# A change to a kernel

A Trainium2 kernel in raw Bass. Each change is traced through the code before it is run; then its result is given, and at the end why.

## The inputs

The reference program's inputs, by name, type and shape:

~~~text
x: float32 [4, 1024, 1024]
ctx_2048: float32 [4, 1024, 1024]
g_xattn: float32 [1]
g_ffn: float32 [1]
L0_xattn_Wq: float32 [1024, 1024]
L0_xattn_bq: float32 [1024]
L0_xattn_Wk: float32 [1024, 1024]
L0_xattn_bk: float32 [1024]
L0_xattn_Wv: float32 [1024, 1024]
L0_xattn_bv: float32 [1024]
L0_xattn_Wo: float32 [1024, 1024]
L0_xattn_bo: float32 [1024]
L0_ffn_w_gate: float32 [1024, 64]
L0_ffn_w_shared_up: float32 [1024, 512]
L0_ffn_w_shared_down: float32 [256, 1024]
L0_ffn_w_up: float32 [64, 1024, 256]
L0_ffn_w_down: float32 [64, 128, 1024]
~~~

## The kernel

This version passes the check below. Parts that the changes do not touch are left out, as marked.

~~~python
from contextlib import ExitStack
import concourse.bass as bass
from concourse import mybir
F32 = mybir.dt.float32
F16 = mybir.dt.float16
BF16 = mybir.dt.bfloat16
I32 = mybir.dt.int32
U32 = mybir.dt.uint32
ALU = mybir.AluOpType
ACT = mybir.ActivationFunctionType
AX_X = mybir.AxisListType.X
P = 128
N = 4096
D = 1024
H = 16
HD = D // H
KC = D // P
EPS = 1e-5
SCALE = 64.0
NEG = -1e30
BLK = 256
NBLK = N // BLK
TOK = P // H
QUAD = 4
PEELED = 3
NQ = BLK // (TOK * QUAD)
NT = N // P
E = 64
TOPK = 6
CAP = 512
TPE = CAP // P
HR = 128
HS = 256
class Step:
    def __init__(self, base, register=None, factor=0):
        self.base, self.register, self.factor = base, register, factor
    def plus(self, n):
        return Step(self.base + n, self.register, self.factor)
    def half(self):
        return Step(self.base // 2, self.register, self.factor // 2)
    def times(self, per, extra=0):
        n = self.base * per + extra
        return max(n, 0) if self.register is None else self.register * (self.factor * per) + n
# ... lines 44 to 51 left out
def work_after(n, proj):
    found = []
    for q, s in enumerate(SLOT if proj else ALONE):
        for stage, lag in (("weighted", 4 if proj else 5), ("turned", 3), ("values", 1), ("scores", 0)):
# ... lines 56 to 63 stand in the diff
        def ps(name, shape, dt=F32):
            return ctx.enter_context(nc.psum_tensor(name, shape, dt))
        def sem(name):
            return ctx.enter_context(nc.semaphore(name))
        wk_wv = [sb(f"wk_wv_{part}", [P, 2, KC, D], F16) for part in ("hi", "lo")]
        def weights(i):
            return [wq_wo[i][:], wk_wv[i][:, 0], wk_wv[i][:, 1]]
        w_hi, w_lo = weights(0), weights(1)
        bias = sb("bias", [P, 3 * KC], F32)
# ... lines 73 to 79 left out
        qk = [sb(f"qk_{part}", [P, 2, 2, P, H], F16) for part in ("hi", "lo")]
        whole = sb("whole", [P, WHOLE, 2, P], F32)
        probs = sb("probs", [P, 2, QUAD, P], F32)
        probs_t = [sb(f"probs_t_{part}", [P, 2, QUAD, P], F16) for part in ("hi", "lo")]
        values = [sb(f"values_{part}", [P, 2, QUAD, HD], F16) for part in ("hi", "lo")]
# ... lines 85 to 100 left out
        w_landed = [sem(f"w_landed{i}") for i in range(4)]
        wo_landed = [sem(f"wo_landed{i}") for i in range(4)]
        wo_hi_made = sem("wo_hi_made")
        wo_lo_made = sem("wo_lo_made")
        w_hi_made = sem("w_hi_made")
# ... lines 106 to 111 stand in the diff
        moments_made = sem("moments_made")
        veps_made = sem("veps_made")
        rstd_made = sem("rstd_made")
# ... lines 115 to 153 left out
        def steps(eng, first, step):
            first()
# ... lines 156 to 160 left out
                    step(Step(PEELED + r, j, 2), True, True, True)
            step(Step(NBLK - 1), True, True, False)
            step(Step(NBLK), False, True, False)
# ... lines 164 to 170 stand in the diff
                    sp.dma_start(x_in[:], x[bass.ds(b.times(BLK), BLK), :].rearrange("(a p) d -> p a d", p=P)
                                 ).then_inc(x_landed, 16)
                def load_ctx(b):
                    sp.wait_ge(ct_made, b.times(1))
                    sp.sem_inc(apart, 1)
                    sp.dma_start(c_in[:], ctx_t[:, bass.ds(b.times(BLK), BLK)].rearrange("(k p) t -> p k t", p=P)
                                 ).then_inc(c_landed, 16)
                def store(b):
                    sp.wait_ge(attn_kept, b.times(NQ, NQ))
                    sp.sem_inc(apart, 1)
                    par = b.base % 2
                    sp.dma_start(attn_dram[bass.ds(b.times(P), P), :],
# ... lines 183 to 188 stand in the diff
                        if m == KC - 1:
                            load_ctx(Step(0))
                        if m == CHUNKS // 2:
                            load_x(Step(1))
                def load_wo():
                    sp.wait_ge(x_turned, 2 * NBLK)
                    sp.wait_ge(ct_made, NBLK)
                    for m in range(KC):
                        sp.wait_ge(wo_lo_made, max(m - 3, 0))
                        sp.dma_start(stage_wo[m % 4], w_o[m * P:(m + 1) * P, :]).then_inc(wo_landed[m % 4], 16)
                def step(b, proj, attend, more):
                    if more:
                        if attend:
                            load_x(b.plus(1))
                        load_ctx(b.plus(1))
                    elif proj:
                        load_wo()
                    if attend:
                        store(b.plus(-1))
                steps(sp, first, step)
                for par in range(2):
# ... lines 210 to 215 stand in the diff
                by_token = mask[:].rearrange("p (t h) -> p t h", h=H)
                pool.affine_select(out=by_token, in_=by_token, compare_op=ALU.is_ge, fill=NEG, base=0,
                                   pattern=[[-H, TOK], [0, H]], channel_multiplier=1).then_inc(consts_made, 1)
                pool.wait_ge(consts_made, 3)
                pool.affine_select(out=by_token, in_=by_token, compare_op=ALU.is_ge, fill=NEG, base=H - 1,
                                   pattern=[[H, TOK], [0, H]], channel_multiplier=-1).then_inc(consts_made, 1)
                def deviation(b, t):
                    pool.wait_ge(moments_made, b.times(2, t + 1))
                    pool.sem_inc(apart, 1)
                    pool.tensor_scalar(veps[:, t:t + 1], moments[:, t, 1:2], EPS, None, ALU.add).then_inc(veps_made, 1)
                    pool.wait_ge(veps_made, b.times(2, t + 1))
                    pool.sem_inc(apart, 1)
                    pool.wait_ge(x_normed, b.times(2, t - 1))
                    pool.tensor_tensor(rstd[:, t:t + 1], veps[:, t:t + 1], power[:], ALU.pow).then_inc(rstd_made, 1)
                def split_ctx(b):
                    pool.wait_ge(ct_hi_made, b.times(1, 1))
                    pool.tensor_tensor(ct_lo[:], c_in[:], ct_hi[:], ALU.subtract).then_inc(ct_made, 1)
                def divide(a, q):
                    pool.wait_ge(rsum_made, a.times(NQ, q + 1))
                    pool.sem_inc(apart, 1)
                    pool.tensor_tensor(probs[:, q % 2], probs[:, q % 2],
                                       rsums[:, q % 2, :].unsqueeze(2).broadcast_to([P, QUAD, P]),
                                       ALU.mult).then_inc(probs_made, 1)
                def first():
                    for t in range(2):
                        deviation(Step(0), t)
                def step(b, proj, attend, more):
                    if proj:
                        split_ctx(b)
                    for n in range(CHUNKS):
                        if more and n in STATS:
                            deviation(b.plus(1), STATS.index(n))
                        if attend:
                            for stage, q in work_after(n - 1, proj):
                                if stage == "scores":
                                    divide(b.plus(-1), q)
                steps(pool, first, step)
            @block.scalar
            def _(act):
                def split_ctx(b):
                    act.wait_ge(c_landed, b.times(16, 16))
                    act.wait_ge(projected, b.times(CHUNKS))
                    act.activation(ct_hi[:], c_in[:], ACT.Copy).then_inc(ct_hi_made, 1)
                def split_w(m):
                    act.wait_ge(w_landed[m % 4], 16 * (m // 4 + 1))
                    act.activation(w_hi[m // KC][:, m % KC, :], stage_w[:, m % 4, :], ACT.Copy, scale=SCALE
                                   ).then_inc(w_hi_made, 1)
                def split_wo(m):
                    act.wait_ge(projected, (NBLK - 1) * CHUNKS + KC)
                    act.wait_ge(wo_landed[m % 4], 16 * (m // 4 + 1))
                    act.activation(wq_wo[0][:, m, :], stage_wo[m % 4], ACT.Copy, scale=SCALE).then_inc(wo_hi_made, 1)
                def turn(b, t):
                    act.wait_ge(x_turned, b.times(2, t + 1))
                    act.wait_ge(projected, b.times(CHUNKS, KC - CHUNKS))
                    act.activation(xt_hi[:, :, t * P:(t + 1) * P], turn_ps[:], ACT.Copy).then_inc(xt_hi_made, 1)
                def keep(b, n):
# ... lines 272 to 276 left out
                    for half in range(2):
                        last = act.activation(kept(b, n, half, 0),
                                              proj_ps[n % 2][0:HD, half * P:(half + 1) * P], ACT.Identity,
                                              bias=bias[0:HD, n:n + 1], scale=1.0 / SCALE)
                    last.then_inc(even_kept, 1)
                def split_qk(b, n):
# ... lines 283 to 286 left out
                    act.activation(part_of_qk(0, b, n), whole_chunk(n), ACT.Copy).then_inc(qk_hi_made, 1)
                def exps(a, q):
                    act.wait_ge(max_made, a.times(NQ, q + 1))
                    act.wait_ge(rsum_made, a.times(NQ, q - 1))
                    for g in range(QUAD):
                        last = act.activation(probs[:, q % 2, g, :], probs[:, q % 2, g, :], ACT.Exp,
                                              bias=neg_max[:, q % 2, g:g + 1],
                                              accum_out=sums[:, q % 2, g:g + 1])
                    last.then_inc(exp_made, 1)
                def keep_probs(a, q):
                    act.wait_ge(probs_turned, a.times(NQ, q + 1))
                    act.wait_ge(attn_made, a.times(NQ, q - 1))
                    act.activation(probs_t[0][:, q % 2], probs_ps[:], ACT.Copy).then_inc(probs_hi_kept, 1)
                def keep_values(a, q):
                    act.wait_ge(values_turned, a.times(NQ, q + 1))
# ... lines 302 to 307 stand in the diff
                            turn(Step(0), m // 4)
                    act.wait_ge(bias_landed, 16)
                def step(b, proj, attend, more):
# ... lines 311 to 331 left out
                steps(act, first, step)
            @block.vector
            def _(dve):
                def moment(b, t):
                    dve.wait_ge(x_landed, b.times(16, 16))
                    for half in range(2):
                        last = dve.bn_stats(stats[:, t, half, :], x_in[:, t, half * 512:(half + 1) * 512])
                    last.then_inc(stats_made, 1)
                    dve.wait_ge(stats_made, b.times(2, t + 1))
                    dve.wait_ge(x_normed, b.times(2, t - 1))
                    dve.sem_inc(apart, 1)
                    dve.bn_aggr(moments[:, t, :], stats[:, t]).then_inc(moments_made, 1)
                def norm(b, t):
                    dve.wait_ge(rstd_made, b.times(2, t + 1))
                    dve.tensor_scalar(x_in[:, t, :], x_in[:, t, :], moments[:, t, 0:1], rstd[:, t:t + 1],
                                      ALU.subtract, ALU.mult).then_inc(x_normed, 1)
                def turn(b, t):
                    dve.wait_ge(xt_hi_made, b.times(2, t + 1))
                    dve.tensor_tensor(xt_lo[:, :, t * P:(t + 1) * P], turn_ps[:], xt_hi[:, :, t * P:(t + 1) * P],
                                      ALU.subtract).then_inc(xt_lo_made, 1)
# ... lines 352 to 407 left out
                def first():
# ... lines 409 to 416 left out
                    dve.wait_ge(bias_landed, 16)
# ... lines 418 to 447 left out
                steps(dve, first, step)
            @block.tensor
            def _(pe):
                def turn(b, t):
# ... lines 452 to 456 left out
                    for k in range(KC):
                        last = pe.transpose(turn_ps[:, k, :], x_in[:, t, k * P:(k + 1) * P], ident[:])
                    last.then_inc(x_turned, 1)
                def project(b, n):
                    part, o = n // KC, n % KC
                    if n == 0:
# ... lines 463 to 475 stand in the diff
                        last = pe.matmul(out, wl, hi[:, k, :], start=False, stop=(k == KC - 1))
                    last.then_inc(projected, 1)
# ... lines 478 to 483 left out
                def scores(a, q):
# ... lines 485 to 489 left out
                    for g in range(QUAD):
# ... lines 491 to 495 left out
                        last = pe.matmul(out, ql, kh, start=False, stop=True)
                    last.then_inc(scored, 1)
                def turn_values(a, q):
# ... lines 499 to 501 left out
                    pe.sem_inc(apart, 1)
                    for g in range(QUAD):
                        last = pe.transpose(values_ps[:, g, :], group(v[:, a.base % 2], q, g), ident[rows(q), rows(q)])
                    last.then_inc(values_turned, 1)
                def turn_probs(a, q):
                    pe.wait_ge(probs_made, a.times(NQ, q + 1))
                    pe.wait_ge(probs_kept, a.times(NQ, q))
                    for g in range(QUAD):
                        last = pe.transpose(probs_ps[:, g, :], probs[:, q % 2, g, :], ident[:])
                    last.then_inc(probs_turned, 1)
                def weigh(a, q):
# ... lines 513 to 515 left out
                    for g in range(QUAD):
                        vh, vl = (v[:, q % 2, g, :] for v in values)
                        ph, pl = (p[:, q % 2, g, :] for p in probs_t)
                        pe.matmul(attn_ps[:, g, :], vh, ph, start=True, stop=False)
                        pe.matmul(attn_ps[:, g, :], vh, pl, start=False, stop=False)
# ... lines 521 to 526 stand in the diff
                    for n in range(CHUNKS):
                        if proj:
                            project(b, n)
# ... lines 530 to 535 left out
                steps(pe, first, step)
def routing_phase(nc, persistent, wo, x, b_o, w_gate, w_shared_up, w_shared_down, attn_dram, rows_dram,
                  table_dram, out):
    ident, gates, apart = persistent["ident"], persistent["gates"], persistent["apart"]
    HC = HS // P
    with ExitStack() as ctx:
        def sb(name, shape, dt):
            return ctx.enter_context(nc.sbuf_tensor(name, shape, dt))
        def ps(name, shape, dt=F32):
            return ctx.enter_context(nc.psum_tensor(name, shape, dt))
        def sem(name):
            return ctx.enter_context(nc.semaphore("r_" + name))
# ... lines 548 to 550 left out
        up = pair("up", [P, KC, 2 * HS])
        down = pair("down", [P, HC, D])
        stage_w = sb("stage_w", [P, 4, D], F32)
        bo_row = sb("bo_row", [P, D], F32)
# ... lines 555 to 559 left out
        yt = pair("yt", [P, KC, P])
# ... lines 561 to 576 left out
        member = sb("member", [P, E], BF16)
        members = sb("members", [P, E], BF16)
        earlier = sb("earlier", [P, P], BF16)
        ones = sb("ones", [P, P], BF16)
# ... lines 581 to 590 left out
        record = sb("record", [P, 2, TOPK, 2], F32)
# ... lines 592 to 595 left out
        up_ps = ps("up_ps", [P, 2 * HS])
        down_ps = ps("down_ps", [P, D])
        gate_pos_ps = ps("gate_pos_ps", [P, 2, E])
        gate_ps, pos_ps = gate_pos_ps[:, 0, :], gate_pos_ps[:, 1, :]
        ht_ps = turn_ps[:, 0:HC, :]
        consts_made = sem("consts_made")
        w_landed = [sem(f"w_landed{i}") for i in range(4)]
        w_hi_made = sem("w_hi_made")
        w_lo_made = sem("w_lo_made")
        row_landed = sem("row_landed")
        bo_made = sem("bo_made")
# ... lines 607 to 627 left out
        score_made = sem("score_made")
        up_made = sem("up_made")
# ... lines 630 to 638 left out
        counted = sem("counted")
        member_made = sem("member_made")
        members_added = sem("members_added")
# ... lines 642 to 644 left out
        tokens_made = sem("tokens_made")
        jobs = [(w_gate, (KC, E), wg[0][:], wg[1][:])]
        jobs += [(w_shared_up[k * P:(k + 2) * P, :], (2, 2 * HS), up[0][:, k:k + 2, :], up[1][:, k:k + 2, :])
# ... lines 648 to 653 stand in the diff
        CHAIN = 14
        def steps(eng, first, step):
            first()
            for t in range(4):
                step(Step(t), True, t >= 1, t >= 2)
            with eng.Fori(0, (NT - 6) // 2) as j:
                for r in range(2):
                    step(Step(4 + r, j, 2), True, True, True)
            step(Step(NT - 2), True, True, True)
            step(Step(NT - 1), True, True, True)
            step(Step(NT), False, True, True)
            step(Step(NT + 1), False, False, True)
        with nc.Block() as block:
            @block.sync
            def _(sp):
                def load(t):
                    par = t.base % 2
                    sp.wait_ge(at_lo_made, t.times(1, -1))
                    sp.sem_inc(apart, 1)
                    half = par
                    sp.dma_start(a_in[:, par].rearrange("p k t -> p (k t)"),
                                 attn_dram[bass.ds(t.plus(-half).times(P // 2), P), half * D:(half + 1) * D]
                                 ).then_inc(a_landed[par], 16)
                    sp.wait_ge(y_made, t.times(1, -1))
                    sp.sem_inc(apart, 1)
                    sp.dma_start(x_in[:, par], x[bass.ds(t.times(P), P), :]).then_inc(x_landed[par], 16)
                def first():
                    load(Step(0))
                    sp.dma_start(bo_row[:], b_o.to_broadcast([P, D])).then_inc(row_landed, 16)
                    for m, (source, _, _, _) in enumerate(jobs):
                        sp.wait_ge(w_lo_made, max(m - 3, 0))
                        sp.dma_start(staged(m), source.rearrange("(k p) n -> p k n", p=P)
                                     ).then_inc(w_landed[m % 4], 16)
                        if m == 3:
                            load(Step(1))
                def clear():
# ... lines 690 to 693 left out
                    for i, spare in enumerate((rows_dram, out)):
                        sp.dma_start(spare[N:N + CAP, :].rearrange("(p a) d -> p a d", p=P),
                                     zeros[:].unsqueeze(1).broadcast_to([P, TPE, D])).then_inc(spare_cleared[i], 16)
                def step(t, project, up, down):
                    loaded = t.register is None and t.base == 0
                    if not loaded and not (t.register is None and t.base + 1 >= NT):
# ... lines 700 to 720 left out
            def _(pool):
# ... lines 722 to 729 left out
                pool.memset(members[:], 0.0).then_inc(consts_made, 1)
# ... lines 731 to 733 left out
                pool.affine_select(out=earlier[:], in_=earlier[:], compare_op=ALU.is_gt, fill=0.0, base=0,
                                   pattern=[[1, P]], channel_multiplier=-1).then_inc(consts_made, 1)
                for r in range(2):
                    pool.iota(record[:, r, :, 0], pattern=[[0, TOPK]], base=r * P, channel_multiplier=1,
                              allow_small_or_imprecise_dtypes=True).then_inc(tokens_made, 1)
                def add_bias(t):
                    par = t.base % 2
                    pool.wait_ge(x_landed[par], t.half().times(16, 16))
                    pool.sem_inc(apart, 1)
                    pool.tensor_tensor(x_in[:, par], x_in[:, par], bo_row[:], ALU.add).then_inc(x_biased, 1)
                def deviation(t):
                    pool.wait_ge(moments_made, t.times(1, 1))
                    pool.sem_inc(apart, 1)
                    pool.tensor_scalar(veps[:], moments[:, 1:2], EPS, None, ALU.add).then_inc(veps_made, 1)
                    pool.wait_ge(veps_made, t.times(1, 1))
                    pool.sem_inc(apart, 1)
                    pool.wait_ge(y_normed, t.times(1))
                    pool.tensor_tensor(rstd[:], veps[:], power[:], ALU.pow).then_inc(rstd_made, 1)
                def scatter(t):
                    par = t.base % 2
                    pool.wait_ge(entry_made, t.times(1, 1))
                    pool.sem_inc(apart, 1)
                    pool.wait_ge(tokens_made, t.times(1, 1))
                    pool.sem_inc(apart, 1)
                    for k in range(TOPK):
                        pool.indirect_dma_start(
                            out=table_dram, out_offset=bass.IndirectOffsetOnAxis(ap=entry[:, par, k:k + 1], axis=0),
                            in_=record[:, par, k, :], in_offset=None, bounds_check=E * CAP - 1,
                            oob_is_err=False).then_inc(scattered[par], 16)
                def advance(t):
                    par = t.base % 2
                    pool.wait_ge(scattered[par], t.half().times(16 * TOPK, 16 * TOPK))
                    pool.sem_inc(apart, 1)
                    pool.tensor_scalar(record[:, par, :, 0], record[:, par, :, 0], 2.0 * P, None, ALU.add
                                       ).then_inc(tokens_made, 1)
                def first():
                    pool.wait_ge(bo_made, 1)
                    add_bias(Step(0))
                def step(t, project, up, down):
                    if not (isinstance(t.times(1), int) and t.base + 1 >= NT):
                        add_bias(t.plus(1))
                    if project:
                        deviation(t)
                    if down:
                        if t.base == 2:
# ... lines 779 to 785 stand in the diff
            @block.scalar
            def _(act):
                def split_attn(t):
# ... lines 789 to 805 stand in the diff
                        act.wait_ge(down_made, s.times(1))
                        act.activation(ht[0][:], ht_ps, ACT.Copy).then_inc(ht_hi_made, 1)
                    if up_it:
                        s = t.plus(-1)
                        act.wait_ge(y_turned, s.times(1, 1))
                        act.wait_ge(up_made, s.times(1))
                        act.activation(yt[0][:], turn_ps[:], ACT.Copy).then_inc(yt_hi_made, 1)
                        act.wait_ge(gate_done, s.times(1, 1))
                        act.wait_ge(member_made, s.times(1))
                        act.activation(score[:], gate_ps, ACT.Sigmoid, scale=1.0 / SCALE).then_inc(score_made, 1)
                        act.wait_ge(up_made, s.times(1, 1))
                        act.wait_ge(gated_made, s.times(1))
                        act.activation(gsig[:], up_ps[:, HS:2 * HS], ACT.Sigmoid, scale=1.0 / SCALE
                                       ).then_inc(gsig_made, 1)
                steps(act, first, step)
            @block.vector
            def _(dve):
                def split_attn(t):
                    dve.wait_ge(at_hi_made, t.times(1, 1))
                    dve.tensor_tensor(at[1][:, t.base % 2], a_in[:, t.base % 2], at[0][:, t.base % 2], ALU.subtract
                                      ).then_inc(at_lo_made, 1)
                def norm(t):
# ... lines 828 to 831 left out
                    dve.tensor_scalar(yn[:, par], y[:, par], moments[:, 0:1], rstd[:], ALU.subtract, ALU.mult
                                      ).then_inc(y_normed, 1)
                def after(t, n):
                    return Step(t.base * CHAIN, t.register, t.factor * CHAIN).times(1, n + 1)
                def route(t):
                    dve.wait_ge(score_made, t.times(1, 1))
                    dve.sem_inc(apart, 1)
                    dve.max(out=best[:], in_=score[:]).then_inc(route_step, 1)
                    dve.wait_ge(route_step, after(t, 0))
                    dve.sem_inc(apart, 1)
# ... lines 842 to 851 left out
                    dve.tensor_scalar(four_e[:], expert[:], float(TPE), None, ALU.mult).then_inc(route_step, 1)
                    dve.wait_ge(route_step, after(t, 5))
                    dve.wait_ge(counted, t.times(1))
                    with nc.allow_low_precision("small whole numbers"):
                        dve.tensor_reduce(member[:], chosen[:].rearrange("p k e -> p e k"), AX_X, ALU.add
                                          ).then_inc(member_made, 1)
                def place(t):
                    par = t.base % 2
                    dve.wait_ge(counted, t.times(1, 1))
                    dve.tensor_tensor(members[:], members[:], member[:], ALU.add).then_inc(members_added, 1)
                    dve.tensor_tensor(picked[:], chosen[:], pos_ps.unsqueeze(1).broadcast_to([P, TOPK, E]),
                                      ALU.mult).then_inc(route_step, 1)
                    dve.wait_ge(route_step, after(t, 7))
                    dve.tensor_reduce(pos[:], picked[:], AX_X, ALU.add).then_inc(route_step, 1)
                    dve.wait_ge(route_step, after(t, 8))
                    dve.tensor_scalar(tile1[:], pos[:], float(P), None, ALU.is_ge).then_inc(route_step, 1)
                    dve.wait_ge(route_step, after(t, 9))
                    dve.scalar_tensor_tensor(tile2[:], pos[:], 2.0 * P, tile1[:], ALU.is_ge, ALU.add
                                             ).then_inc(route_step, 1)
                    dve.scalar_tensor_tensor(raw[:], pos[:], float(E * TPE), four_e[:], ALU.mult, ALU.add
                                             ).then_inc(route_step, 1)
                    dve.wait_ge(route_step, after(t, 10))
                    dve.scalar_tensor_tensor(tile3[:], pos[:], 3.0 * P, tile2[:], ALU.is_ge, ALU.add
                                             ).then_inc(route_step, 1)
                    dve.wait_ge(scattered[par], t.half().times(16 * TOPK))
                    dve.tensor_scalar(record[:, par, :, 1], best[:, 0:TOPK], gates[:, 3:4], rtotal[:],
                                      ALU.mult, ALU.mult).then_inc(route_step, 1)
# ... lines 879 to 890 stand in the diff
                        split_attn(t.plus(1))
                    if down_it:
# ... lines 893 to 899 stand in the diff
                                                 ALU.mult, ALU.add).then_inc(result_made, 1)
                    if up_it:
                        s = t.plus(-1)
                        dve.wait_ge(yt_hi_made, s.times(1, 1))
                        dve.tensor_tensor(yt[1][:], turn_ps[:], yt[0][:], ALU.subtract).then_inc(yt_lo_made, 1)
                    if project:
# ... lines 906 to 910 left out
                        dve.scalar_tensor_tensor(y[:, par], o_ps[:], gates[:, 2:3], x_in[:, par],
                                                 ALU.mult, ALU.add).then_inc(y_made, 1)
                        dve.wait_ge(y_made, t.times(1, 1))
                        for half in range(2):
                            last = dve.bn_stats(stats[:, half, :], y[:, par, half * 512:(half + 1) * 512])
                        last.then_inc(stats_made, 1)
                        dve.wait_ge(stats_made, t.times(1, 1))
                        dve.wait_ge(y_normed, t.times(1))
                        dve.sem_inc(apart, 1)
# ... lines 920 to 927 stand in the diff
                        dve.scalar_tensor_tensor(gated[:], up_ps[:, HS:2 * HS], 1.0 / SCALE ** 2, gsig[:],
                                                 ALU.mult, ALU.mult).then_inc(gated_made, 1)
                        dve.wait_ge(gated_made, s.times(1, 1))
                        dve.wait_ge(h_turned, s.times(1))
                        dve.tensor_tensor(hidden[:], gated[:], up_ps[:, 0:HS], ALU.mult).then_inc(hidden_made, 1)
                steps(dve, first, step)
            @block.tensor
            def _(pe):
                def three(to, stationary, moving, chunks, these=None):
                    for c in these or range(chunks):
                        pe.matmul(to, stationary(0, c), moving(0, c), start=(c == 0), stop=False)
                        pe.matmul(to, stationary(0, c), moving(1, c), start=False, stop=False)
                        last = pe.matmul(to, stationary(1, c), moving(0, c), start=False, stop=(c == chunks - 1))
                    return last
                def project(t, half, these=None):
                    cols = slice(half * 512, (half + 1) * 512)
                    return three(o_ps[:, cols], lambda i, c: at[i][:, t.base % 2, c, :],
# ... lines 945 to 950 stand in the diff
                        pe.wait_ge(y_made, t.times(1))
                        project(t, 0)
                    if down_it:
                        s = t.plus(-2)
                        pe.wait_ge(hidden_made, s.times(1, 1))
                        pe.wait_ge(yt_lo_made, s.times(1, 1))
# ... lines 957 to 967 stand in the diff
                        s = t.plus(-2)
                        pe.wait_ge(ht_lo_made, s.times(1, 1))
                        pe.wait_ge(result_made, s.times(1))
                        for half in range(2):
                            cols = slice(half * 512, (half + 1) * 512)
                            last = three(down_ps[:, cols], lambda i, c: ht[i][:, c, :],
                                         lambda i, c: down[i][:, c, cols], HC)
                        last.then_inc(down_made, 1)
                    if up_it:
# ... lines 977 to 979 left out
                        for k in range(KC):
                            last = pe.transpose(turn_ps[:, k, :], yn[:, s.base % 2, k * P:(k + 1) * P], ident[:])
                        last.then_inc(y_turned, 1)
                    if project_it:
                        project(t, 1, range(KC // 2, KC)).then_inc(o_made, 1)
                    if up_it:
                        s = t.plus(-1)
                        if s.base == 0:
                            pe.wait_ge(w_lo_made, len(jobs))
                        pe.wait_ge(yt_lo_made, s.times(1, 1))
                        pe.wait_ge(route_step, s.times(CHAIN, 8 - CHAIN))
                        for c in range(KC):
                            for i in range(2):
                                for w in range(2):
                                    last = pe.matmul(gate_ps, yt[i][:, c, :], wg[w][:, c, :],
                                                     start=(c == 0 and i == 0 and w == 0),
# ... lines 996 to 1003 stand in the diff
    with ExitStack() as ctx:
        def sb(name, shape, dt):
            return ctx.enter_context(nc.sbuf_tensor(name, shape, dt))
        def ps(name, shape, dt=F32):
            return ctx.enter_context(nc.psum_tensor(name, shape, dt))
        def sem(name):
            return ctx.enter_context(nc.semaphore("e_" + name))
# ... lines 1011 to 1016 left out
        UP, DOWN = 0, 1
# ... lines 1018 to 1038 left out
        gathered = [[sem(f"gathered{i}_{k}") for k in range(TPE)] for i in range(2)]
        w_landed = [[sem(f"w_landed{part}{i}") for i in range(2)] for part in (UP, DOWN)]
        w_hi_made = [sem(f"w_hi_made{part}") for part in (UP, DOWN)]
        w_lo_made = [sem(f"w_lo_made{part}") for part in (UP, DOWN)]
# ... lines 1043 to 1070 left out
        with nc.Block() as block:
            @block.sync
            def _(sp):
                def load_w(e):
                    par = e.base % 2
                    for part in (UP, DOWN):
                        sp.wait_ge(w_lo_made[part], e.times(1, -1))
                        sp.sem_inc(apart, 1)
                    sp.dma_start(w_in[:, par, 0:WU].rearrange("p (k n) -> p k n", k=KC),
                                 w_up[bass.ds(e.times(D), D), :].rearrange("(k p) n -> p k n", p=P)
                                 ).then_inc(w_landed[UP][par], 16)
                    sp.dma_start(w_in[:, par, WU:WU + D], w_down[bass.ds(e.times(HR), HR), :]
                                 ).then_inc(w_landed[DOWN][par], 16)
                def first():
                    sp.dma_start(table[:].rearrange("p c o -> p (c o)"),
                                 table_dram.rearrange("(p c) o -> p (c o)", p=P)).then_inc(table_landed, 16)
                    load_w(Step(0))
                    for k in range(TPE):
                        sp.wait_ge(gathered[0][k], 16)
                    load_w(Step(1))
                def step(e, up, down):
                    if more(e, 2):
                        load_w(e.plus(2))
                steps(sp, first, step)
# ... lines 1095 to 1255 left out
            def _(pe):
# ... lines 1257 to 1264 left out
                def up_half(e, part, half):
                    par = e.base % 2
                    out = (g_ps, v_ps)[part][:]
                    for c in range(half * KC // 2, (half + 1) * KC // 2):
# ... lines 1269 to 1272 left out
                        last = pe.matmul(out, wl, xt_hi[:, par, c, :], start=False, stop=(c == KC - 1))
                    if half == 1:
                        last.then_inc((g_made, v_made)[part], 1)
# ... lines 1276 to 1286 left out
                def first():
                    for k in range(TPE):
                        turn(Step(0), k)
                def step(e, up, down):
                    if up:
                        pe.wait_ge(w_lo_made[UP], e.times(1, 1))
# ... lines 1293 to 1299 left out
                    if down:
                        s = e.plus(-1)
                        pe.wait_ge(h_lo_made, s.times(1, 1))
                        pe.wait_ge(w_lo_made[DOWN], s.times(1, 1))
                        for k in range(TPE):
                            down_tile(s, k)
                steps(pe, first, step)
def gated_cross_attention_and_moe(nc, x, ctx_t, w_qkv, b_qkv, w_o, b_o, gains, w_gate, w_shared_up,
                                  w_shared_down, w_up, w_down, out):
    attn_dram = nc.dram_tensor("attn_dram", [NBLK * P, KC * BLK], F32, kind="Internal").ap()
    rows_dram = nc.dram_tensor("rows_dram", [N + CAP, D], F32, kind="Internal").ap()
    table_dram = nc.dram_tensor("table_dram", [E * CAP, 2], F32, kind="Internal").ap()
    with ExitStack() as ctx:
        def sb(name, shape, dt):
            return ctx.enter_context(nc.sbuf_tensor(name, shape, dt))
        persistent = {
# ... lines 1316 to 1346 stand in the diff
def kernel(**inputs):
    import numpy as np
    import concourse.bacc as bacc
# ... lines 1350 to 1353 left out
    arrays = {
        "x": a["x"].reshape(N, D),
        "ctx_t": a["ctx_2048"].reshape(N, D).T,
        "w_qkv": np.concatenate([a[w + "Wq"].T, a[w + "Wk"].T, a[w + "Wv"].T], axis=0),
        "b_qkv": np.concatenate([a[w + "bq"], a[w + "bk"], a[w + "bv"]]).reshape(3 * KC, P).T,
        "w_o": a[w + "Wo"].T,
        "b_o": a[w + "bo"].reshape(1, D),
        "gains": np.concatenate([a["g_xattn"], a["g_ffn"]]).reshape(1, 2),
# ... lines 1362 to 1375 left out
~~~

## The check

Each version is built for the chip and then run in the instruction-level simulator with its race detector on. The run must end, and the outputs must be finite and agree with the reference within bounds. A version can fail by a data race, a semaphore race, a deadlock, NaN or inf, wrong values, a read of memory that it has not written, or a refusal by the build. The simulator fills memory that was never written with NaN and refuses most reads of bytes that still belong to an earlier tile.

## Change 1, to the kernel above

~~~diff
--- before.py
+++ after.py
@@ -56,8 +56,8 @@
             if s + lag == n:
                 found.append((stage, q))
     return sorted(found, key=lambda f: f[1])
-def attention_phase(nc, persistent, wq_wo, x, ctx_t, w_qkv, b_qkv, w_o, attn_dram):
-    ident, apart = persistent["ident"], persistent["apart"]
+def attention_phase(nc, persistent, gains, wq_wo, x, ctx_t, w_qkv, b_qkv, w_o, attn_dram):
+    ident, gates, apart = persistent["ident"], persistent["gates"], persistent["apart"]
     with ExitStack() as ctx:
         def sb(name, shape, dt):
             return ctx.enter_context(nc.sbuf_tensor(name, shape, dt))
@@ -106,6 +106,9 @@
         w_lo_made = sem("w_lo_made")
         bias_landed = sem("bias_landed")
         consts_made = sem("consts_made")
+        ident_made = sem("ident_made")
+        gains_landed = sem("gains_landed")
+        tanh_made = sem("tanh_made")
         x_landed = sem("x_landed")
         c_landed = sem("c_landed")
         stats_made = sem("stats_made")
@@ -164,7 +167,6 @@
         with nc.Block() as block:
             @block.sync
             def _(sp):
-                sp.dma_start(bias[:], b_qkv).then_inc(bias_landed, 16)
                 def load_x(b):
                     sp.wait_ge(x_turned, b.times(2))
                     sp.sem_inc(apart, 1)
@@ -183,6 +185,8 @@
                                  attn[:, par].rearrange("p a k t -> p (a k t)")).then_inc(attn_stored[par], 16)
                 def first():
                     load_x(Step(0))
+                    sp.dma_start(gates[:, 2:4], gains.to_broadcast([P, 2])).then_inc(gains_landed, 16)
+                    sp.dma_start(bias[:], b_qkv).then_inc(bias_landed, 16)
                     for m in range(CHUNKS):
                         sp.wait_ge(w_lo_made, max(m - 3, 0))
                         sp.dma_start(stage_w[:, m % 4, :], w_qkv[m * P:(m + 1) * P, :]).then_inc(w_landed[m % 4], 16)
@@ -210,6 +214,10 @@
                     sp.wait_ge(attn_stored[par], 16 * NBLK // 2)
             @block.gpsimd
             def _(pool):
+                pool.memset(ident[:], 0.0).then_inc(ident_made, 1)
+                pool.wait_ge(ident_made, 1)
+                pool.affine_select(out=ident[:], in_=ident[:], compare_op=ALU.not_equal, fill=1.0, base=0,
+                                   pattern=[[-1, P]], channel_multiplier=1).then_inc(ident_made, 1)
                 pool.memset(power[:], -0.5).then_inc(consts_made, 1)
                 pool.memset(mask[:], 0.0).then_inc(consts_made, 1)
                 pool.wait_ge(consts_made, 2)
@@ -302,6 +310,10 @@
                     act.wait_ge(attn_made, a.times(NQ, q - 1))
                     act.activation(values[0][:, q % 2], values_ps, ACT.Copy).then_inc(values_hi_kept, 1)
                 def first():
+                    act.wait_ge(gains_landed, 16)
+                    act.activation(gates[:, 0:2], gates[:, 2:4], ACT.Tanh).then_inc(tanh_made, 1)
+                    act.wait_ge(tanh_made, 1)
+                    act.activation(gates[:, 2:4], gates[:, 0:2], ACT.Copy, scale=1.0 / SCALE).then_inc(tanh_made, 1)
                     for m in range(KC):
                         split_w(m)
                         if m in (1, 4):
@@ -463,13 +475,16 @@
                         pe.wait_ge(xt_lo_made, b.times(2, 2))
                     if n == KC:
                         pe.wait_ge(ct_made, b.times(1, 1))
-                    if o == 0 and b.register is None and b.base == 0:
+                    first = b.register is None and b.base == 0
+                    if first and o == 0 and n > 0:
                         pe.wait_ge(w_lo_made, n + KC)
                     pe.wait_ge(even_kept, b.times(CHUNKS, n - 1))
                     pe.wait_ge(odd_kept, b.times(CHUNKS, n - 1))
                     hi, lo = (xt_hi, xt_lo) if part == 0 else (ct_hi, ct_lo)
                     out = proj_ps[n % 2][:, 0:BLK]
                     for k in range(KC):
+                        if first and n == 0:
+                            pe.wait_ge(w_lo_made, k + 1)
                         wh, wl = (w[part][:, k, o * P:(o + 1) * P] for w in (w_hi, w_lo))
                         pe.matmul(out, wh, hi[:, k, :], start=(k == 0), stop=False)
                         pe.matmul(out, wh, lo[:, k, :], start=False, stop=False)
@@ -521,6 +536,7 @@
                         last = pe.matmul(attn_ps[:, g, :], vl, ph, start=False, stop=True)
                     last.then_inc(attn_made, 1)
                 def first():
+                    pe.wait_ge(ident_made, 2)
                     for t in range(2):
                         turn(Step(0), t)
                 def step(b, proj, attend, more):
@@ -648,6 +664,7 @@
                  for k in range(0, KC, 2)]
         jobs += [(w_shared_down[k * P:(k + 1) * P, :], (1, D), down[0][:, k:k + 1, :], down[1][:, k:k + 1, :])
                  for k in range(HC)]
+        EARLY = 3
         def staged(m):
             chunks, width = jobs[m][1]
             return stage_w[:, m % 4, 0:chunks * width].rearrange("p (k n) -> p k n", k=chunks)
@@ -779,7 +796,12 @@
                             pool.wait_ge(table_cleared, 16)
                         if t.base >= 4:
                             advance(t.plus(-4))
-                        scatter(t.plus(-2))
+                        if t.register is None and t.base == NT:
+                            scatter(t.plus(-2))
+                            advance(t.plus(-3))
+                            scatter(t.plus(-1))
+                        elif t.register is not None or t.base < NT:
+                            scatter(t.plus(-2))
                 steps(pool, first, step)
                 for r in range(2):
                     pool.wait_ge(scattered[r], 16 * TOPK * NT // 2)
@@ -789,17 +811,20 @@
                     act.wait_ge(a_landed[t.base % 2], t.half().times(16, 16))
                     act.wait_ge(o_made, t.times(1, -1))
                     act.activation(at[0][:, t.base % 2], a_in[:, t.base % 2], ACT.Copy).then_inc(at_hi_made, 1)
+                def split_weights(some):
+                    for m in some:
+                        act.wait_ge(w_landed[m % 4], 16 * (m // 4 + 1))
+                        act.activation(jobs[m][2], staged(m), ACT.Copy, scale=SCALE).then_inc(w_hi_made, 1)
                 def first():
                     split_attn(Step(0))
-                    for m, (_, _, hi, _) in enumerate(jobs):
-                        act.wait_ge(w_landed[m % 4], 16 * (m // 4 + 1))
-                        act.activation(hi, staged(m), ACT.Copy, scale=SCALE).then_inc(w_hi_made, 1)
-                        if m == 0:
-                            act.wait_ge(row_landed, 16)
-                            act.activation(bo_row[:], bo_row[:], ACT.Copy, scale=gates[:, 0:1]).then_inc(bo_made, 1)
+                    act.wait_ge(row_landed, 16)
+                    act.activation(bo_row[:], bo_row[:], ACT.Copy, scale=gates[:, 0:1]).then_inc(bo_made, 1)
+                    split_weights(range(0, EARLY))
                 def step(t, project, up_it, down_it):
                     if not (isinstance(t.times(1), int) and t.base + 1 >= NT):
                         split_attn(t.plus(1))
+                    if t.register is None and t.base == 0:
+                        split_weights(range(EARLY, len(jobs)))
                     if down_it:
                         s = t.plus(-2)
                         act.wait_ge(h_turned, s.times(1, 1))
@@ -879,12 +904,14 @@
                     dve.wait_ge(route_step, after(t, 13))
                     dve.scalar_tensor_tensor(entry[:, par], tile3[:], float(1 - P * E * TPE), raw[:], ALU.mult, ALU.add
                                              ).then_inc(entry_made, 1)
+                def split_weights(some):
+                    for m in some:
+                        dve.wait_ge(w_hi_made, m + 1)
+                        dve.scalar_tensor_tensor(jobs[m][3], staged(m), SCALE, jobs[m][2], ALU.mult, ALU.subtract
+                                                 ).then_inc(w_lo_made, 1)
                 def first():
                     split_attn(Step(0))
-                    for m, (_, _, hi, lo) in enumerate(jobs):
-                        dve.wait_ge(w_hi_made, m + 1)
-                        dve.scalar_tensor_tensor(lo, staged(m), SCALE, hi, ALU.mult, ALU.subtract
-                                                 ).then_inc(w_lo_made, 1)
+                    split_weights(range(0, EARLY))
                     dve.wait_ge(consts_made, 6)
                 def step(t, project, up_it, down_it):
                     if not (isinstance(t.times(1), int) and t.base + 1 >= NT):
@@ -893,7 +920,8 @@
                         s = t.plus(-2)
                         dve.wait_ge(ht_hi_made, s.times(1, 1))
                         dve.tensor_tensor(ht[1][:], ht_ps, ht[0][:], ALU.subtract).then_inc(ht_lo_made, 1)
-                        place(s)
+                        if not (t.register is None and t.base == NT + 1):
+                            place(s)
                         dve.wait_ge(down_made, s.times(1, 1))
                         dve.wait_ge(out_stored[s.base % 2], s.half().times(16))
                         dve.scalar_tensor_tensor(result[:, s.base % 2], down_ps[:], gates[:, 3:4], y[:, s.base % 2],
@@ -920,8 +948,12 @@
                         dve.bn_aggr(moments[:], stats[:]).then_inc(moments_made, 1)
                     if up_it:
                         route(t.plus(-1))
+                    if t.register is None and t.base == NT:
+                        place(t.plus(-1))
                     if project:
                         norm(t)
+                    if t.register is None and t.base == 0:
+                        split_weights(range(EARLY, len(jobs)))
                     if up_it:
                         s = t.plus(-1)
                         dve.wait_ge(gsig_made, s.times(1, 1))
@@ -945,6 +977,12 @@
                                  lambda i, c: wo[i][:, c, cols], KC, these)
                 def first():
                     pe.wait_ge(consts_made, 6)
+                def positions(s):
+                    pe.wait_ge(member_made, s.times(1, 1))
+                    pe.wait_ge(members_added, s.times(1))
+                    pe.wait_ge(score_made, s.times(1, 1))
+                    pe.matmul(pos_ps, earlier[:], member[:], start=True, stop=False)
+                    pe.matmul(pos_ps, ones[:], members[:], start=False, stop=True).then_inc(counted, 1)
                 def step(t, project_it, up_it, down_it):
                     if project_it:
                         pe.wait_ge(at_lo_made, t.times(1, 1))
@@ -957,11 +995,8 @@
                         for c in range(HC):
                             last = pe.transpose(ht_ps[:, c, :], hidden[:, c * P:(c + 1) * P], ident[:])
                         last.then_inc(h_turned, 1)
-                        pe.wait_ge(member_made, s.times(1, 1))
-                        pe.wait_ge(members_added, s.times(1))
-                        pe.wait_ge(score_made, s.times(1, 1))
-                        pe.matmul(pos_ps, earlier[:], member[:], start=True, stop=False)
-                        pe.matmul(pos_ps, ones[:], members[:], start=False, stop=True).then_inc(counted, 1)
+                        if not (t.register is None and t.base == NT + 1):
+                            positions(s)
                     if project_it:
                         project(t, 1, range(0, KC // 2))
                     if down_it:
@@ -996,8 +1031,12 @@
                                                      stop=(c == KC - 1 and i == 1 and w == 1))
                         last.then_inc(gate_done, 1)
                         pe.wait_ge(hidden_made, s.times(1))
-                        three(up_ps[:], lambda i, c: yt[i][:, c, :], lambda i, c: up[i][:, c, :], KC
-                              ).then_inc(up_made, 1)
+                        for these in (range(0, KC // 2), range(KC // 2, KC)):
+                            last = three(up_ps[:], lambda i, c: yt[i][:, c, :], lambda i, c: up[i][:, c, :], KC,
+                                         these)
+                            if t.register is None and t.base == NT and these[0] == 0:
+                                positions(s)
+                        last.then_inc(up_made, 1)
                 steps(pe, first, step)
 def expert_phase(nc, persistent, w_up, w_down, rows_dram, table_dram, out):
     ident, apart = persistent["ident"], persistent["apart"]
@@ -1316,31 +1355,11 @@
             "ident": sb("ident", [P, P], F32),
             "gates": sb("gates", [P, 4], F32),
         }
-        ident, gates = persistent["ident"], persistent["gates"]
-        persistent["apart"] = apart = ctx.enter_context(nc.semaphore("apart"))
-        cleared = ctx.enter_context(nc.semaphore("cleared"))
-        gains_landed = ctx.enter_context(nc.semaphore("gains_landed"))
-        tanh_made = ctx.enter_context(nc.semaphore("tanh_made"))
-        with nc.Block() as block:
-            @block.sync
-            def _(sp):
-                sp.dma_start(gates[:, 2:4], gains.to_broadcast([P, 2])).then_inc(gains_landed, 16)
-            @block.scalar
-            def _(act):
-                act.wait_ge(gains_landed, 16)
-                act.activation(gates[:, 0:2], gates[:, 2:4], ACT.Tanh).then_inc(tanh_made, 1)
-                act.wait_ge(tanh_made, 1)
-                act.activation(gates[:, 2:4], gates[:, 0:2], ACT.Copy, scale=1.0 / SCALE).then_inc(tanh_made, 1)
-            @block.gpsimd
-            def _(pool):
-                pool.memset(ident[:], 0.0).then_inc(cleared, 1)
-                pool.wait_ge(cleared, 1)
-                pool.affine_select(out=ident[:], in_=ident[:], compare_op=ALU.not_equal, fill=1.0, base=0,
-                                   pattern=[[-1, P]], channel_multiplier=1)
+        persistent["apart"] = ctx.enter_context(nc.semaphore("apart"))
         with ExitStack() as until_routed:
             wq_wo = [until_routed.enter_context(nc.sbuf_tensor(f"wq_wo_{part}", [P, KC, D], F16))
                      for part in ("hi", "lo")]
-            attention_phase(nc, persistent, wq_wo, x, ctx_t, w_qkv, b_qkv, w_o, attn_dram)
+            attention_phase(nc, persistent, gains, wq_wo, x, ctx_t, w_qkv, b_qkv, w_o, attn_dram)
             routing_phase(nc, persistent, wq_wo, x, b_o, w_gate, w_shared_up, w_shared_down, attn_dram, rows_dram,
                           table_dram, out)
         expert_phase(nc, persistent, w_up, w_down, rows_dram, table_dram, out)
~~~

### Trace

1. The hunks, in order.
 - `attention_phase` takes `gains` and `gates`, and gets semaphores `ident_made`, `gains_landed` and `tanh_made`.
 - SP: the bias load moves after `load_x(Step(0))`, and the gains load into `gates[:, 2:4]` joins it.
 - Pool: builds `ident` in the attention block. ACT: builds the tanh gates in `first`.
 - PE `project`: for block 0, n = 0, one `w_lo_made` wait per k. PE `first` waits `ident_made` 2.
 - Routing: `EARLY = 3`. Weight splits on ACT and DVE are cut into jobs 0 to 2 in `first` and the rest in step 0.
 - Routing tail: `place`, `positions` and `scatter` for tile 31 move from t = 33 to t = 32, on DVE, PE and Pool. The `up_ps` chain is cut in two halves.
 - The top-level block that made `ident` and `gates` is removed.

2. Ident. Is it read before it is built? `pool.memset(ident[:], 0.0)` gives `ident_made` 1, Pool waits for 1, and `affine_select` gives 2. PE waits for 2 before its first `turn`, so every later PE read in program order is covered. The GPSIMD page's warning about Q7 cores is met by the wait between the two Pool instructions.

3. Gates. The DMA lands (16), ACT waits 16, Tanh reads columns 2:4 and writes 0:2, ACT waits `tanh_made` 1, and Copy overwrites 2:4. The write after read is ordered by that wait. The printed readers are in the routing block, a later block. SP issues the gains load before any weight load, so ACT's new wait delays the splits without a cycle. Three semaphores left and three arrived. The bias load keeps its own semaphore and its waiters.

4. PE `project`, block 0. For n = 0 the trips wait w_lo_made 1, 2, ..., 8 before reading weight chunk k, and job m = k writes `w_hi[0][:, k]`. For n = 8 the wait is 16, for n = 16 it is 24. Does the local `first` break `steps(pe, first, step)`? It is local to `project`, so the outer function is untouched. These waits are no stronger than the old total of 8.

5. Early weights in routing. There are 1 + 4 + 2 = 7 jobs. SP's waits are `max(m - 3, 0)`: m = 4, 5, 6 need 1, 2, 3. Jobs 0 to 2 in `first` supply 3, so SP finishes its `first` without the late splits. `load(Step(1))` at m = 3 has both waits at 0.
 In step 0 ACT does `split_attn(1)` and then jobs 3 to 6, with waits w_landed[3] 16 and w_landed[0], [1], [2] 32, all issued. DVE reaches its late splits after `norm(0)`, which needs Pool's rstd and PE's o_made 1; the printed part of tile 0's projection waits on no job. PE's first use of the job weights waits `w_lo_made` 7 at s.base 0. No slot is overwritten early, since job 4 overwrites slot 0 only after w_lo_made 1.

6. Split `up_ps` chain. `these` is range(0, 4) and then range(4, 8). start is set at c = 0 and stop at c = 7, and `up_made` is raised on the last matmul. At t = 32 `positions(31)` goes between the halves and writes `pos_ps`, in another tensor. Does its start clear bits of `up_ps`? The PSUM page says a first matmul clears the whole 2 KiB bank. `up_ps` is [P, 512] fp32, which fills one bank, so the start in `gate_pos_ps` cannot reach an aligned `up_ps`. `gate_ps` shares the bank with `pos_ps`, but its sums are finished and read, by `score_made` 32.

7. Cycle test at t = 32. PE: gate 31 done, then the first `up` half, then wait member_made 32, members_added 31, score_made 32. ACT scores after gate_done 32 and member_made 31, before it waits up_made 32. DVE does place(30), result 30, yt_lo, route(31) (member_made 32), then place(31), which waits counted 32. PE gives counted 31 in the down part and 32 after the first half. DVE needs up_made 32 only after place(31). No cycle is found.
 The chain values hold: place(30), route(31), place(31) is the same order as before, and PE's gate wait is 14 * 31 - 6 = 428 = 14 * 30 + 8, the step of place(30) that reads `pos_ps`.

8. Pool at t = 32. `t.base >= 4` gives advance(28). Then scatter(30) waits entry_made 31 and tokens_made 31; 2 iotas plus advances 0 to 28 make 31. The new branch then runs advance(29), with wait scattered[1] >= 14 * 96 + 96 = 1440. That is the count after tiles 1, 3, ..., 29, 15 scatters of 96, so it is exact. tokens_made becomes 32 and scatter(31) runs, reading `record[:, 1, k, :]` by six indirect DMAs that raise scattered[1] toward 1536.
 DVE place(31) waits scattered[1] >= 1440 too, before writing column 1 of that record. That is sound.

9. Pool at t = 33. `step(Step(NT + 1), False, False, True)` has down True, so the unchanged lines run first: `if t.base >= 4: advance(t.plus(-4))`. This is advance(29) again. In the old code it was the one needed before scatter(31). Now that work was already done at t = 32. The new `elif t.register is not None or t.base < NT` skips only the scatter, not the advance.

10. Is the second advance(29) ordered behind scatter(31)? It writes `record[:, 1, :, 0]`, the token column of the record that scatter(31) reads. Its wait is scattered[1] >= 1440, already met at t = 32 before scatter(31) was issued. `add_bias` is skipped since base + 1 >= NT, and `deviation` is skipped since project is False, so no wait stands between the last `indirect_dma_start` and the `tensor_scalar`. The wait for 1536 comes only after `steps(pool, first, step)`.
 Does queue order help? The Trainium skill's DMA page states that the ordering an author has is the completion semaphore, and SDMA engines move the bytes after Pool has generated descriptors. So nothing orders the DMA reads before the write. If the write lands first, tile 31's tokens 3968 to 4095 become 256 larger and point past the real rows.

11. Other effects of the extra advance: tokens_made goes to 33, and no printed wait needs it. The removed `place` and `positions` at t = 33 are guarded correctly by `t.base == NT + 1`, which leaves the Pool `advance` as the unguarded member of the moved group.

12. Weighing. The moved set-up, the weight splits and the t = 32 chain close. The duplicate advance(29) at t = 33 is executed on every run and is unordered with scatter(31)'s reads of `record[:, 1]`. A race detector should meet it before any output comparison; wrong token values are the secondary possibility. The forecast is a data race on `record`.

Verdict before the run: it fails with a data race (chance of passing: 5 in 100).

### Result

The version failed with a data race.

~~~text
RaceCondition: Single-core race (core 0)
WRITE(record) without proper synchronization with prior op READ(record) that updates r_scattered1 to 1456, but this WRITE only waited on r_scattered1 >= 1440. The prior op is SDMA packets on SWDGE queue 0 (qPoolDynamic) engines 0,1,2,3,4,5,6,7,8,9,10,11,12,13,14,15 (#186 on engine 0).
Prior Instruction I-10800 :  PL DMACopy out=[dt.float32@table_dram_set:[[2, 32768], [1, 2]]] in=[dt.float32@record_set+12:[[24, 128], [1, 2]], dt.int32@entry_set+6:[[12, 128], [1, 1]], R[Pool_val_32767_10798]] queue=qPoolDynamic mode=Copy oob_is_err=False cce_op=AluOpType.bypass single_packet=False ant_dge_precooked=False  update:S[r_scattered1]+=16
Current Instruction I-10818 :  PL TensorScalarPtr out=[dt.float32@record_set+12:[[24, 128], [2, 6]]] in=[dt.float32@record_set+12:[[24, 128], [2, 6]], 256] op0=AluOpType.add reverse0=False op1=AluOpType.bypass reverse1=False apply_transpose=False is_tensor_scalar_addr=False is_scalar_tensor_tensor=False is_tensor_tensor_scan=False negate_second_output=False  update:S[r_tokens_made]++1
~~~

## Trying a fix

Steps 9 and 10 found it: at t = 33 `advance(t.plus(-4))` (I-10818) rewrites `record` from offset 12 having waited only for 1440. The reading DMA I-10800, first of scatter(31), raises r_scattered1 to 1456. Advance(29) must run once, so the t = 33 call goes.

~~~diff
--- before.py
+++ after.py
@@ -795,5 +795,5 @@
                         if t.base == 2:
                             pool.wait_ge(table_cleared, 16)
-                        if t.base >= 4:
+                        if t.base >= 4 and not (t.register is None and t.base == NT + 1):
                             advance(t.plus(-4))
                         if t.register is None and t.base == NT:
~~~

With the guard, advances 0 to 29 run once each. tokens_made ends at 2 + 30 = 32, just what scatter(31) waits for, and nothing writes `record` after it. The loop steps carry a register and keep their advance. A second fault could hide in what the stopped run had not reached: the end of tile 31 or the expert phase, which the change leaves alone. A pass is likely. Chance of passing: 91 in 100.

The patched version passed the check.

The pass confirms that withholding the t = 33 advance removes the race and that the rest of the run, expert phase included, meets the check; the patched version was not run on a chip. The patch cures the fault by dropping the surplus write. It adds no wait and gives up none of the change: tile 31 is still placed and scattered at t = 32.

## Why change 1 failed

The deciding rule rests on the Trainium skill's DMA page: a wait on the DMA's completion semaphore for the full count orders a DMA's read before a later write by a compute engine, and here the write had neither that nor anything else to order it. Before the change, advance(29) ran once, at t = 33, and its wait covered scatter(29), the last reader of that record half; scatter(31) followed it and waited for tokens_made 32. A chip can be harmed: tile 31's token numbers may go out 256 too large (not run).

The trace in hindsight. Steps 9 and 10 decided it, and both hold on the repeated advance and its spent wait.

Step 10's "no wait stands between the last `indirect_dma_start` and the `tensor_scalar`" is false as written: advance's own wait for 1440 stands there, though already satisfied. The other recounted values hold: 7 jobs, 428, 1440, 1536, tokens 3968 to 4095, and 31 tokens_made before advance(29).

The pass of the patched version supports the closings in steps 2 to 8 in the simulator. The wrong values of steps 10 and 12 were not run to an output.

To carry over. When the last trips of a software pipeline are pulled one step earlier, check that every member of the moved group, here `advance` as well as `scatter`, is withheld in the old final trip, and that a repeated write's wait counts the DMAs issued since that read the bytes it writes.
